# A change to a kernel

A Trainium2 kernel in raw Bass. Each change is traced through the code before it is run; then its result is given, and at the end why.

## The inputs

From the reference program:

~~~python
kernel_name = 'mk_lm_tower_d1_tok_ids512_r4_daef56'
~~~

The reference program's inputs, by name, type and shape:

~~~text
x: int32 [16, 256]
fside_BS_position: float32 [16, 256]
L0_tok_embeddings: float32 [3072, 128]
L0_tok_centers: float32 [3072]
L0_tok_log_variances: float32 [3072]
L0_attn_W_DQ: float32 [128, 64]
L0_attn_W_UQ: float32 [64, 256]
L0_attn_W_QR: float32 [64, 256]
L0_attn_W_DKV: float32 [128, 128]
L0_attn_W_UK: float32 [128, 64]
L0_attn_W_UV: float32 [128, 128]
L0_attn_W_KR: float32 [128, 64]
L0_attn_W_VR: float32 [128, 512]
L0_attn_W_O: float32 [512, 128]
L0_attn_q_ln_w: float32 [64]
L0_attn_kv_ln_w: float32 [128]
L0_attn_q_head_norm_w: float32 [64]
L0_attn_k_head_norm_w: float32 [64]
L0_ffn_w1: float32 [64, 128, 256]
L0_ffn_b1: float32 [64, 256]
L0_ffn_w2: float32 [64, 256, 128]
L0_ffn_b2: float32 [64, 128]
L0_ffn_router_w: float32 [128, 64]
L0_ffn_router_b: float32 [64]
~~~

## The kernel

This version passes the check below. Parts that the changes do not touch are left out, as marked.

~~~python
from contextlib import ExitStack
from dataclasses import dataclass
import numpy as np
import concourse.bass as bass
from concourse import mybir
F32 = mybir.dt.float32
F32R = mybir.dt.float32r
I32 = mybir.dt.int32
ACT = mybir.ActivationFunctionType
ALU = mybir.AluOpType
AX = mybir.AxisListType
P = 128
BATCH, SEQ, DIM = 16, 256, 128
TOKENS = BATCH * SEQ
# ... lines 15 to 19 left out
HEADS, KV, HD, DN, DR = 8, 2, 64, 32, 32
GROUP = HEADS // KV
LQ, LKV = 64, 128
EXPERTS, HIDDEN, ACTIVE = 64, 256, 42
DROPPED = EXPERTS - ACTIVE
# ... lines 25 to 28 left out
GT = 512
GROUPS = 4
SWEEP_TOKENS = GROUPS * GT
SWEEPS = TOKENS // SWEEP_TOKENS
WRING = 4
SPLIT_EARLY = 2
EARLY = GROUPS
NORM_PARTS = (slice(0, 16), slice(16, 24), slice(24, 32))
ROUNDS_OF_CHOICE = [(taken, op) for taken in range(0, DROPPED, 8) for op in ("max", "marks", "take")
                    if op != "marks" or DROPPED - taken < 8]
PARTS = 2
BLOCKS = 24
# ... lines 41 to 48 left out
HRING = 3
# ... lines 50 to 55 left out
LOW_AT, MIDDLE_AT, HIGH_AT = 34816, 53760, 135680
LATE_AT, TABLE_AT = 201984, 214272
def after(eng, sem, value):
    if not isinstance(value, int) or value > 0:
        eng.wait_ge(sem, value)
def hold(eng, sem, value):
    eng.wait_ge(sem, value)
    if not isinstance(value, int):
# ... lines 64 to 83 left out
def in_range(t, n):
    return not isinstance(t, int) or 0 <= t < n
def lm_tower(nc, tok, pos, emb, centers, logvar, w_dq, w_uq, w_qr, w_dkv, w_uk, w_uv, w_kr, w_vr, w_o,
# ... lines 87 to 92 left out
    with ExitStack() as whole:
# ... lines 94 to 101 left out
        rstd = keep("rstd", [P, TILES])
        ones = keep("ones", [P, P])
        with ExitStack() as attention:
# ... lines 105 to 125 left out
            mixed = part("mixed", [P, HRING, QUAD, DIM])
# ... lines 127 to 130 left out
            with ExitStack() as tower:
                flag = tower.enter_context(nc.sbuf_tensor("flag", [1, 1], I32))
                e = embed_buffers(nc, tower)
                npos = tower.enter_context(nc.sbuf_tensor("npos", [P, TILES], F32))
# ... lines 135 to 137 left out
                spent, flag_of = embed_by_block(nc, tok, pos, centers, logvar, emb, e, ident, ones, ones_row, causal,
                                                npos, wsum, rsum, source, flag, by_slot, mixed, mixed_rows, stored,
# ... lines 140 to 143 left out
            with ExitStack() as mid:
# ... lines 145 to 151 left out
                neg_max = mid.enter_context(nc.sbuf_tensor("neg_max", [P, 4, HEADS], F32))
                rowsum = mid.enter_context(nc.sbuf_tensor("rowsum", [P, 4, HEADS], F32))
# ... lines 154 to 156 left out
                tile_copied = mid.enter_context(nc.semaphore("tile_copied"))
                low = Place(nc, LOW_AT)
                middle = Place(nc, MIDDLE_AT)
                high = Place(nc, HIGH_AT)
                f = expert_buffers(nc, mid, low, high)
# ... lines 162 to 164 left out
                comb_t = middle("comb_t", [EXPERTS, TOKENS])
                gelu_out = high("gelu_out", [P, 4, HIDDEN // P, GT])
                weighed = high("weighed", [P, 2, GT])
                y_sum = high("y_sum", [P, SWEEPS, GROUPS, GT])
                loader = ExpertLoads(f, comb_t, comb_rows, w1, b1, w2, b2)
                def make_router(ps_x, ps_l, ps_c):
                    return routing(nc, mid, Place(nc, middle.at), high, ps_x, ps_l, ps_c, h, ident, ones_row,
                                   router_rev, router_b_rev, mv, rstd, x_hi, x_lo, comb_t, y_sum, f, b_t)
                last_heads = front(nc, block, mid, h, ident, ones, w, w_loaded, wsum, rsum, source, late_s, late_in,
                                   e["table"], mixed, mixed_rows, stored, rows_back, qk, v_all, rms, rms_ready, res_added, tile_copied)
# ... lines 175 to 177 left out
                route(block, router, qk_normed, y_ready, mv_copied, comb_t, comb_rows, f, loader)
                experts(nc, block, mid, middle, high, h, ident, x_hi, x_lo, f, loader, b_t, gelu_out, weighed, y_sum,
                        router, out)
def load_attention(sp, w, loaded, w_dq, w_uq, w_qr, w_dkv, w_uk, w_uv, w_kr, w_vr, w_o, q_ln, kv_ln, q_hn, k_hn,
# ... lines 182 to 195 left out
    for g in range(KV):
        heads_of = slice(g * GROUP, (g + 1) * GROUP)
        cols = slice(heads_of.start * DN, heads_of.stop * DN)
# ... lines 199 to 202 left out
        for lat in (slice(0, LQ), slice(LQ, 2 * LQ)):
            load(w["q_in"][lat, :, g, 0:DN], w_uq[:, cols].rearrange("k (j n) -> k j n", n=DN))
            load(w["q_in"][lat, :, g, DN:HD], w_qr[:, cols].rearrange("k (j n) -> k j n", n=DR))
# ... lines 206 to 227 left out
def store_mixed(sp, mixed, rows, i, stored):
    sp.dma_start(rows[slot_rows(0, i), :].rearrange("(p s) d -> p s d", p=P), mixed[:, i % HRING]
                 ).then_inc(stored[i % HRING], 16)
def embed_by_block(nc, tok, pos, centers, logvar, emb, e, ident, ones, ones_row, causal, npos, wsum, rsum, source, flag,
                   by_slot, mixed, mixed_rows, stored, scattered, late_s, late_in, load_weights):
    QUADS = TILES // QUAD
    table = e["table"]
    with ExitStack() as ctx:
        def sb(name, shape, dt=F32):
            return ctx.enter_context(nc.sbuf_tensor("b_" + name, shape, dt))
        def sem(name):
            handle = ctx.enter_context(nc.semaphore("b_" + name))
            numbers.append(handle.num)
            return handle
# ... lines 242 to 285 left out
        ps_b = ctx.enter_context(nc.psum_tensor("b_ps_b", [P, 512], F32))
# ... lines 287 to 333 left out
        def _(sp):
# ... lines 335 to 352 left out
            for i in range(LOADS_OF_HALF):
                sp.wait_ge(mixed_copied, i + 1)
                store_mixed(sp, mixed, mixed_rows[0], i, stored)
# ... lines 356 to 392 left out
        def _(act):
            act.wait_ge(blocks_in, 32)
            act.activation(block_exp[:], blocks[:, 1, :], ACT.Exp, scale=-1.0).then_inc(block_expd, 1)
            def squares(q):
# ... lines 397 to 399 left out
                for k in range(QUAD):
                    t = q * QUAD + k
                    last = act.activation(square[:, q % 2, k, :], of_tile(q, k)[:, 0:P], ACT.Square,
                                          bias=npos[:, t:t + 1])
# ... lines 404 to 412 left out
            def copy_mixed(i):
# ... lines 414 to 416 left out
                act.activation(mixed[:, i % HRING].rearrange("p s d -> p (s d)"), ps_mixed[:], ACT.Copy
# ... lines 418 to 432 left out
        def _(dve):
# ... lines 434 to 531 left out
            low, high, weakest = (over_tiles(ps_b[:, edges_at][:, k * BLOCKS:(k + 1) * BLOCKS]) for k in range(3))
            position = over_blocks(tokpos[:, 1, :])
            dve.tensor_tensor(far[:], low, position, ALU.subtract)
            link(dve.tensor_tensor(beyond[:], position, high, ALU.subtract))
# ... lines 536 to 551 left out
        def _(pe):
# ... lines 553 to 582 left out
            def mix(i):
                pe.wait_ge(copied, i + 1)
                after(pe, mixed_copied, i)
                for s in range(QUAD):
                    last = pe.matmul(ps_mixed[:, s * DIM:(s + 1) * DIM], gauss_t[:, i % 2, s * P:(s + 1) * P],
                                     table[:, i * QUAD + s, :], start=True, stop=True)
                last.then_inc(mixed_ready, 1)
            pe.wait_ge(table_in, 16)
            turn(0)
            for i in range(LOADS_OF_HALF):
# ... lines 593 to 598 left out
                mix(i)
# ... lines 600 to 602 left out
def embed_general(nc, block, signals, e, h, ident, npos, wsum_out, rsum_out, source, mixed_rows, stored, flag_of, spent):
# ... lines 604 to 606 left out
    with ExitStack() as ctx:
        def sb(name, shape, dt=F32):
            return ctx.enter_context(nc.sbuf_tensor("g_" + name, shape, dt))
        def sem(name):
            return signals.enter_context(nc.semaphore("g_" + name))
# ... lines 612 to 640 left out
        def _(act):
            def square(t, r):
                if in_range(t, TILES):
                    after(act, chosen, t - (RING - 1))
                    act.activation(z[:, r, :], cent[:], ACT.Square, bias=npos[:, bass.ds(t, 1)]).then_inc(squared, 1)
# ... lines 646 to 659 left out
            def body(act):
                act.activation(neg_prec[:], neg_prec[:], ACT.Exp, scale=-1.0).then_inc(prec_exp, 1)
# ... lines 662 to 683 left out
        def _(dve):
# ... lines 685 to 696 left out
            def step(t, r):
# ... lines 698 to 706 left out
                if not isinstance(t, int) or t >= 3:
# ... lines 708 to 744 left out
def front(nc, block, signals, h, ident, ones, w, w_loaded, wsum, rsum, source, late_s, late_in, table, mixed,
# ... lines 746 to 758 left out
    with ExitStack() as ctx:
        def sb(name, shape, dt=F32):
            return ctx.enter_context(nc.sbuf_tensor("p_" + name, shape, dt))
        def sem(name):
            return signals.enter_context(nc.semaphore("p_" + name))
# ... lines 764 to 769 left out
        rstd = sb("rstd", [P, 2, QUAD])
        shift = sb("shift", [P, 2, QUAD])
        warm = sb("warm", [P, 1])
        halves = sb("halves", [P, 2])
        xn = sb("xn", [P, QUAD, DIM])
# ... lines 775 to 804 left out
        ln_ready = sem("ln_ready")
# ... lines 806 to 855 left out
        def _(sp):
            for i in range(LOADS_OF_HALF):
                sp.wait_ge(late_copied, i + 1)
                store_mixed(sp, mixed, mixed_rows[1], i, stored)
# ... lines 860 to 871 left out
        def _(act):
# ... lines 873 to 876 left out
            def norm_x(q):
                if in_range(q, QUADS):
                    act.wait_ge(ln_ready, q + 1)
                    after(act, x_turned, q)
                    for k in range(QUAD):
                        last = act.activation(xn[:, k, :], h[:, q * QUAD + k, :], ACT.Identity,
                                              scale=rstd[:, q % 2, k:k + 1], bias=shift[:, q % 2, k:k + 1])
                    last.then_inc(x_normed, 1)
            def copy_x(q):
                if in_range(q, QUADS):
                    act.wait_ge(x_turned, q + 1)
                    act.activation(x_t[:, q % 2], ps_xkv[:], ACT.Copy).then_inc(x_copied, 1)
# ... lines 889 to 900 left out
            def copy_tile(n):
                if in_range(n, TILES):
# ... lines 903 to 910 left out
                    act.activation(qk[:, t, HEADS:NH, 0:DN], k_nope, ACT.Copy, scale=rms_of)
                    act.activation(qk[:, t, HEADS:NH, DN:HD], k_rope, ACT.Copy)
                    act.activation(v_all[:, t, :], ps_rkv[:, b, RES_COLS:RES_COLS + KV_COLS][:, V_AT], ACT.Copy,
                                   scale=rms_of).then_inc(tile_copied, 1)
# ... lines 915 to 919 left out
            def copy_late_mixed(i):
                act.wait_ge(late_mixed, i + 1)
                act.wait_ge(stored[i % HRING], 16 * (STORES_OF_HALF + i // HRING))
                act.activation(mixed[:, i % HRING].rearrange("p s d -> p (s d)"), ps_rkv[:, 1 + i % 2, :], ACT.Copy
# ... lines 924 to 926 left out
            for i in range(LOADS_OF_HALF):
# ... lines 928 to 932 left out
                if i == LOADS_OF_HALF - 1:
                    copy_x(0)
# ... lines 935 to 937 left out
            for s in range(QUADS + 1):
# ... lines 939 to 946 left out
                copy_x(s + 1)
# ... lines 948 to 952 left out
        def _(dve):
# ... lines 954 to 966 left out
            def deviations(q):
                if in_range(q, QUADS):
                    b = q % 2
                    dve.wait_ge(x_rooted, q + 1)
                    link(dve.reciprocal(rstd[:, b], x_root[:, b]))
                    dve.scalar_tensor_tensor(out=shift[:, b], in0=mean_var[:, b, :, 0], scalar=-1.0, in1=rstd[:, b],
                                             op0=ALU.mult, op1=ALU.mult).then_inc(ln_ready, 1)
# ... lines 974 to 1046 left out
        def _(pe):
# ... lines 1048 to 1070 left out
            def turn_x(q):
                if in_range(q, QUADS):
                    pe.wait_ge(x_normed, q + 1)
                    after(pe, c_copied, q)
                    for k in range(QUAD):
                        last = pe.transpose(ps_xkv[:, k * P:(k + 1) * P], xn[:, k, :], ident[:])
                    last.then_inc(x_turned, 1)
# ... lines 1078 to 1116 left out
            for i in range(LOADS_OF_HALF):
                if i + 1 < LOADS_OF_HALF:
                    turn_late(i + 1)
                else:
                    turn_x(0)
                mix_late(i)
            for s in range(QUADS + 1):
# ... lines 1124 to 1128 left out
                turn_x(s + 1)
# ... lines 1130 to 1137 left out
def attend(nc, block, signals, h, ident, causal, w_out, k_scale, qk, v_all, rms, rms_ready, res_added, tile_copied, qkn, v_s, q_t,
           k_t, neg_max, rowsum, rinv, mv, make_router, last_head_sums, last_head_roots, last_head_rms):
    UNITS = 2 * BATCH
    FIRST_EXPS = 5
    LAST = UNITS + 1
    with ExitStack() as ctx:
        def sb(name, shape, dt=F32):
            return ctx.enter_context(nc.sbuf_tensor(name, shape, dt))
        def sem(name):
            return signals.enter_context(nc.semaphore(name))
        sm = sb("sm", [P, 4, HEADS, SEQ])
        p_t = sb("p_t", [P, 2, HEADS, P])
# ... lines 1150 to 1158 left out
        router = make_router(banks_s[0:2], banks_s[2:4], banks_p)
# ... lines 1160 to 1171 left out
        p_turned = sem("p_turned")
        p_copied = sem("p_copied")
        mixed = sem("mixed")
# ... lines 1175 to 1180 left out
        def blocks_before(u, r):
            whole = u // 2 if isinstance(u, int) else (u - r % 2) // 2
# ... lines 1183 to 1192 left out
        def _(act):
            def copy_k(u, r):
                if in_range(u, UNITS):
                    q, s = r % 2, r // 2 % 2
                    act.wait_ge(k_turned, u + 1)
                    act.activation(k_t[:, s, q * P:(q + 1) * P], ps_ko[:, 0, :], ACT.Copy, scale=k_scale[:, 0:1]
                                   ).then_inc(k_copied, 1)
            def copy_p(u, r, k):
                if in_range(u, UNITS):
                    act.wait_ge(p_turned, blocks_before(u, r) + k + 1)
                    act.activation(p_t[:, k], ps_p[:], ACT.Copy).then_inc(p_copied, 1)
            def exps(u, r, heads_of):
                if in_range(u, UNITS):
# ... lines 1206 to 1208 left out
                    for n in heads_of:
                        last = act.activation(sm[:, r, n, 0:keys], sm[:, r, n, 0:keys], ACT.Exp,
                                              bias=neg_max[:, r, n:n + 1], accum_out=rowsum[:, r, n:n + 1])
# ... lines 1212 to 1217 left out
            def step(u, r):
                copy_p(u - 4, r, 0)
# ... lines 1220 to 1223 left out
                if r % 2:
                    copy_p(u - 4, r, 1)
                exps(u - 1, (r - 1) % 4, range(0, FIRST_EXPS))
                if isinstance(u, int) and u == 0:
                    last_head_roots(act)
            copy_k(0, 0)
            all_steps(act, step)
            copy_p(UNITS - 3, 1, 0)
            exps(UNITS - 1, 3, range(FIRST_EXPS, HEADS))
            copy_mv(UNITS - 8)
# ... lines 1234 to 1246 stand in the diff
        @block.gpsimd
        def _(pool):
            def norm_qk(u, r):
                if in_range(u, UNITS):
                    after(pool, q_turned, u - 1)
                    pool.tensor_tensor(qkn[:, r % 2], qk[:, u], rms[:, bass.ds(u, 1), :]
                                       .rearrange("p a n -> p (a n)").unsqueeze(2).broadcast_to([P, NH, HD]),
                                       ALU.mult).then_inc(qk_normed, 1)
            def copy_v(u, r):
                if in_range(u, UNITS):
                    q, s = r % 2, r // 2 % 2
                    after(pool, mixed, u - 2 - q)
# ... lines 1259 to 1266 left out
            def step(u, r):
# ... lines 1268 to 1270 left out
                if isinstance(u, int) and u == UNITS - 1:
                    pool.wait_ge(mv_copied, NORM_PARTS[0].stop // 4)
                    router.roots(pool, 0)
# ... lines 1274 to 1279 left out
            router.split_bias(pool)
            norm_p(UNITS - 1, 3)
            copy_v(UNITS - 1, 3)
            router.low_x(pool, 0)
            router.low_x(pool, 1)
            pool.wait_ge(mv_copied, NORM_PARTS[1].stop // 4)
            router.roots(pool, 1)
            router.norm_late(pool, 4)
            router.norm_late(pool, 5)
            router.low_x(pool, 2)
            router.weigh_early(pool, 0)
            router.low_x(pool, 3)
            pool.wait_ge(mv_copied, NORM_PARTS[2].stop // 4)
            router.roots(pool, 2)
            router.norm_late(pool, 6)
            router.norm_late(pool, 7)
        @block.vector
        def _(dve):
# ... lines 1298 to 1301 left out
            def copy_o(u):
                if in_range(u, UNITS):
                    dve.wait_ge(mixed, u + 1)
# ... lines 1305 to 1322 left out
            def maximum(u, r):
                if in_range(u, UNITS):
                    dve.wait_ge(masked, u + 1)
                    dve.tensor_reduce(neg_max[:, r, :], sm[:, r, :, 0:(r % 2 + 1) * P], AX.X, ALU.max, negate=True
                                      ).then_inc(max_ready, 1)
# ... lines 1328 to 1331 left out
            def statistics(u, slot):
                if in_range(u, UNITS):
                    hold(dve, y_added, u + 1)
                    if not isinstance(u, int) or u > 0:
# ... lines 1336 to 1341 left out
            def step(u, r):
                copy_o(u - 5)
                copy_q(u, r)
                maximum(u - 1, (r - 1) % 4)
# ... lines 1346 to 1352 left out
                    statistics(u - 5, (r - 5) % 4)
                if isinstance(u, int) and u == 0:
                    last_head_sums(dve)
                if isinstance(u, int) and u == 1:
                    last_head_rms(dve)
# ... lines 1358 to 1384 stand in the diff
            add_y(UNITS - 1)
            statistics(UNITS - 1, 3)
        @block.tensor
        def _(pe):
            def project_out(u):
# ... lines 1390 to 1395 left out
            def turn_p(u, r, k):
                if in_range(u, UNITS):
                    if k == 0:
                        pe.wait_ge(p_normed, u + 1)
                    after(pe, p_copied, blocks_before(u, r) + k)
                    for n in range(HEADS):
                        last = pe.transpose(ps_p[:, n, :], sm[:, r, n, k * P:(k + 1) * P], ident[:])
                    last.then_inc(p_turned, 1)
# ... lines 1404 to 1418 left out
            def mix(u, r):
                if in_range(u, UNITS):
                    q, s = r % 2, r // 2 % 2
                    if in_range(u + 5, UNITS):
                        pe.wait_ge(k_copied, u + 6)
                    else:
                        pe.wait_ge(o_copied, u)
                    pe.wait_ge(v_ready, u + 1)
                    for k in range(q + 1):
                        pe.wait_ge(p_copied, blocks_before(u, r) + k + 1)
                        for g in range(KV):
                            at = slice(g * HD, (g + 1) * HD)
                            last = pe.matmul(ps_ko[at, :, :].rearrange("p j q -> p (j q)"), v_s[:, s, k, at],
                                             p_t[:, k, g * GROUP:(g + 1) * GROUP, :].rearrange("p j q -> p (j q)"),
                                             start=(k == 0), stop=(k == q))
                    last.then_inc(mixed, 1)
# ... lines 1435 to 1445 left out
            def step(u, r):
                v = u - 4
                turn_p(v, r, 0)
                turn_k(u + 1, (r + 1) % 4)
                score(u, r)
                if r % 2:
                    turn_p(v, r, 1)
                project_out(u - 5)
                mix(v, r)
# ... lines 1455 to 1459 left out
            all_steps(pe, step)
            turn_p(UNITS - 3, 1, 0)
            project_out(UNITS - 4)
            pe.wait_ge(masked, UNITS)
            router.turn_x(pe, 0)
# ... lines 1465 to 1477 stand in the diff
            mix(UNITS - 1, 3)
            project_out(UNITS - 1)
        return router, qk_normed, y_ready, mv_copied
class Place:
    def __init__(self, nc, at):
# ... lines 1483 to 1487 left out
        handle = self.nc.alloc_sbuf_tensor_at(name, shape, dt, offset=self.at)
        self.at = self.at + (size + 31) // 32 * 32
        return handle
@dataclass
class Routing:
# ... lines 1493 to 1498 stand in the diff
    first_exps: object
    second_exps: object
# ... lines 1501 to 1506 stand in the diff
    choose_rounds: object
    choose_round: object
    choose_end: object
    copy_b1: object
    turn_x: object
    logit: object
    turn_b1: object
    turn_comb: object
    hi_ready: object
    x_used: object
    exp_one: object
    b1_copied: object
    comb_copied: object
def routing(nc, signals, sb, lasting, ps_x, ps_l, ps_c, h, ident, ones_row, router_rev, router_b_rev, mv, rstd, x_hi,
            x_lo, comb_t, y_sum, f, b_t):
    QT = GT // P
# ... lines 1523 to 1529 stand in the diff
    rb = sb("rb", [1, EXPERTS])
    rb_hi = sb("rb_hi", [1, EXPERTS], F32R)
    rb_lo = sb("rb_lo", [1, EXPERTS], F32R)
    ones_r = sb("ones_r", [1, P], F32R)
    xn = sb("r_xn", [P, XN, QT, DIM])
    x_s = sb("x_s", [P, 2, GT])
    neg_max = sb("r_neg_max", [P, 2, QT])
    e1 = sb("e1", [P, 2, QT, EXPERTS])
    s1 = sb("s1", [P, 2, QT])
    r1 = sb("r1", [P, QT])
    neg_p_early = sb("neg_p", [P, 2, QT, EXPERTS])
    e2_early = sb("e2", [P, 2, QT, EXPERTS])
    comb = lasting("comb", [P, 2, QT, EXPERTS])
    left = lasting("left", [P, QT, EXPERTS])
    low = lasting("low", [P, QT, 8])
    top = lasting("top", [P, 2, QT, EXPERTS])
    s2 = lasting("s2", [P, QT])
    r2 = lasting("r2", [P, 2, QT])
    power = lasting("r_power", [P, TILES])
    var_eps = lasting("r_var_eps", [P, TILES])
    neg_mean = lasting("r_neg_mean", [P, TILES])
    shift = lasting("r_shift", [P, TILES])
    half_group = QT * EXPERTS
    loads = sem("r_loads")
    bias_step = sem("r_bias_step")
    bias_ready = sem("r_bias_ready")
# ... lines 1556 to 1561 stand in the diff
    hi_ready = sem("hi_ready")
    x_used = sem("x_used")
    logits = sem("logits")
    max_ready = sem("r_max_ready")
    exp_one = sem("exp_one")
    p_step = sem("p_step")
# ... lines 1568 to 1572 left out
    comb_turned = sem("comb_turned")
    comb_copied = sem("comb_copied")
    b1_turned = sem("b1_turned")
    b1_copied = sem("b1_copied")
    def cols(q):
        return slice(q * GT, (q + 1) * GT)
    def kept(early, group, q):
        if q < EARLY:
            return early[:, q % 2]
        at = slice((q - EARLY) % 2 * half_group, ((q - EARLY) % 2 + 1) * half_group)
        return y_sum[:, SWEEPS - 1, group + (q - EARLY) // 2, at].rearrange("p (k e) -> p k e", k=QT)
# ... lines 1584 to 1587 left out
    def spread(of_tile):
        return of_tile.unsqueeze(2).broadcast_to([P, QT, EXPERTS])
    def load_router(sp):
        sp.dma_start(rw[:], router_rev).then_inc(loads, 16)
        sp.dma_start(rb[:], router_b_rev.rearrange("(a n) -> a n", a=1)).then_inc(loads, 16)
    def split_bias(pool):
# ... lines 1594 to 1598 left out
    def roots(pool, part):
        at = NORM_PARTS[part]
        pool.memset(power[:, at], -0.5)
        pool.tensor_scalar(neg_mean[:, at], mv[:, at, 0], -1.0, None, ALU.mult)
        pool.tensor_scalar(var_eps[:, at], mv[:, at, 1], LN_EPS, None, ALU.add).then_inc(root_step, 1)
        pool.wait_ge(root_step, 2 * part + 1)
# ... lines 1605 to 1617 stand in the diff
        pool.wait_ge(turned, q - XN + 1)
        for k in range(QT):
            t = q * QT + k
            last = pool.tensor_scalar(xn[:, q % XN, k, :], h[:, t, :], rstd[:, t:t + 1], shift[:, t:t + 1], ALU.mult,
                                      ALU.add)
        last.then_inc(normed_late, 1)
    def copy_x(act, q):
        if in_range(q, QUADS):
            b = q % 2
            act.wait_ge(turned, q + 1)
            after(act, x_used, q - 1)
            act.activation(x_s[:, b], ps_x[b], ACT.Copy).then_inc(x_copied, 1)
            act.activation(x_hi[:, cols(q)], ps_x[b], ACT.Copy).then_inc(hi_ready, 1)
    def first_exps(act, q):
        if in_range(q, QUADS):
            b = q % 2
            act.wait_ge(max_ready, q + 1)
            for k in range(QT):
                last = act.activation(e1[:, b, k, :], ps_l[b][:, k * EXPERTS:(k + 1) * EXPERTS], ACT.Exp,
                                      bias=neg_max[:, b, k:k + 1], accum_out=s1[:, b, k:k + 1])
            last.then_inc(exp_one, 1)
    def second_exps(act, q):
        if in_range(q, QUADS):
            act.wait_ge(p_ready, q + 1)
            act.activation(e2(q), neg_p(q), ACT.Exp, scale=-1.0).then_inc(exp_two, 1)
    def weigh_early(pool, q):
        b = q % 2
        pool.wait_ge(r2_ready, q + 1)
        after(pool, comb_turned, q - 1)
        pool.tensor_tensor(comb[:, b], top[:, b], spread(r2[:, b]), ALU.mult).then_inc(comb_ready, 1)
    def weigh(act, q):
        if in_range(q, QUADS):
            b = q % 2
            act.wait_ge(r2_ready, q + 1)
            after(act, comb_turned, q - 1)
            for k in range(QT):
                last = act.activation(comb[:, b, k, :], top[:, b, k, :], ACT.Copy, scale=r2[:, b, k:k + 1])
            last.then_inc(comb_ready, 1)
    def copy_comb(act, q):
# ... lines 1657 to 1662 stand in the diff
                           ).then_inc(x_used, 1)
    def maximum(dve, q):
        if in_range(q, QUADS):
            b = q % 2
            dve.wait_ge(logits, q + 1)
            dve.tensor_reduce(neg_max[:, b], ps_l[b][:, 0:QT * EXPERTS].rearrange("p (k e) -> p k e", k=QT),
                              AX.X, ALU.max, negate=True).then_inc(max_ready, 1)
    def probabilities(dve, q):
        if in_range(q, QUADS):
            b = q % 2
            dve.wait_ge(exp_one, q + 1)
            dve.reciprocal(r1[:], s1[:, b]).then_inc(p_step, 1)
            dve.wait_ge(p_step, q + 1)
            dve.scalar_tensor_tensor(out=neg_p(q), in0=e1[:, b], scalar=-1.0, in1=spread(r1[:]), op0=ALU.mult,
                                     op1=ALU.mult).then_inc(p_ready, 1)
    def choose_round(dve, q, n):
        taken, op = ROUNDS_OF_CHOICE[n]
        before = q * (2 * len(ROUNDS_OF_CHOICE) + 2)
# ... lines 1681 to 1684 left out
        for half, tiles in enumerate((range(0, QT // 2), range(QT // 2, QT))):
# ... lines 1686 to 1695 left out
    def choose_end(dve, q):
        b, rounds = q % 2, len(ROUNDS_OF_CHOICE)
        before = q * (2 * rounds + 2)
        dve.wait_ge(top_step, before + 2 * rounds)
        dve.wait_ge(exp_two, q + 1)
        dve.scalar_tensor_tensor(out=top[:, b], in0=left[:], scalar=MARK, in1=e2(q), op0=ALU.is_gt,
                                 op1=ALU.mult).then_inc(top_step, 1)
        dve.wait_ge(top_step, before + 2 * rounds + 1)
        dve.tensor_reduce(s2[:], top[:, b], AX.X, ALU.add).then_inc(top_step, 1)
        dve.wait_ge(top_step, before + 2 * rounds + 2)
        dve.reciprocal(r2[:, b], s2[:]).then_inc(r2_ready, 1)
    def choose_rounds(dve, q, first, stop):
        for n in range(first, stop):
            choose_round(dve, q, n)
    def copy_b1(dve):
        dve.wait_ge(b1_turned, 1)
        dve.tensor_copy(b_t[:], ps_c[1][:, 0:(HC + 1) * EXPERTS].rearrange("p (c e) -> p c e", c=HC + 1)
                        ).then_inc(b1_copied, 1)
    def turn_x(pe, q):
# ... lines 1715 to 1722 stand in the diff
            last.then_inc(turned, 1)
    def logit(pe, q):
        if in_range(q, QUADS):
            b = q % 2
            pe.wait_ge(bias_ready, 1)
            after(pe, exp_one, q - 1)
            for n, part in enumerate((rb_hi, rb_lo)):
                pe.matmul(ps_l[b][:, 0:QT * EXPERTS], ones_r[:],
                          part[:].unsqueeze(1).broadcast_to([1, QT, EXPERTS]), start=(n == 0), stop=False)
            pe.wait_ge(x_copied, q + 1)
            for k in range(QT):
                last = pe.matmul(ps_l[b][:, k * EXPERTS:(k + 1) * EXPERTS], x_s[:, b, k * P:(k + 1) * P], rw[:],
                                 start=False, stop=(k == QT - 1))
            last.then_inc(logits, 1)
    def turn_b1(pe):
        pe.wait_ge(f["b1_in"], 16)
        pe.wait_ge(f["b2_in"], 16)
        for c in range(HC):
            pe.transpose(ps_c[1][:, c * EXPERTS:(c + 1) * EXPERTS], f["b1_rows"][:, c * P:(c + 1) * P],
                         ident[0:EXPERTS, 0:EXPERTS])
        last = pe.transpose(ps_c[1][:, HC * EXPERTS:(HC + 1) * EXPERTS], f["b2_rows"][:], ident[0:EXPERTS, 0:EXPERTS])
        last.then_inc(b1_turned, 1)
    def turn_comb(pe, q):
        if in_range(q, QUADS):
            after(pe, comb_copied, q - 1)
            pe.wait_ge(comb_ready, q + 1)
# ... lines 1749 to 1756 stand in the diff
    @block.sync
    def _(sp):
        sp.wait_ge(qk_normed, TILES)
        router.load_router(sp)
        loader.biases(sp)
        sp.wait_ge(y_ready, TILES)
        for r in range(WRING):
            loader.weights(sp, r, r)
        for q in range(EARLY):
            loader.write_rows(sp, router, q)
            sp.wait_ge(f["rows_out"], 16 * (q + 1))
            for r in range(WRING):
                loader.first_row(sp, r, q)
# ... lines 1770 to 1789 stand in the diff
        router.second_exps(act, 7)
    @block.gpsimd
    def _(pool):
        def early_weights(r):
            round_weights(pool, f, r, r, 32)
            rest_of_weights(pool, f, r, f["hi_copied"], r + 1)
        early_weights(0)
        router.weigh_early(pool, 1)
        router.low_x(pool, 4)
        early_weights(1)
        router.low_x(pool, 5)
        router.weigh_early(pool, 2)
        router.low_x(pool, 6)
        router.low_x(pool, 7)
        router.weigh_early(pool, 3)
# ... lines 1805 to 1848 stand in the diff
    return {
        "w_raw": low("w_raw", [P, WRING, 2, HIDDEN]),
        "w_hi": low("w_hi", [P, WRING, 2, HIDDEN], F32R),
        "w_lo": high("w_lo", [P, WRING, 2, HIDDEN], F32R),
        "c_row": high("c_row", [P, WRING, SWEEP_TOKENS]),
# ... lines 1854 to 1865 left out
class ExpertLoads:
    def __init__(self, f, comb_t, comb_rows, w1, b1, w2, b2):
        self.f, self.comb_t, self.comb_rows, self.w1, self.b1, self.w2, self.b2 = f, comb_t, comb_rows, w1, b1, w2, b2
# ... lines 1869 to 1876 left out
    def write_rows(self, sp, router, q):
        at = slice(q * GT, (q + 1) * GT)
        sp.wait_ge(router.comb_copied, q + 1)
        sp.dma_start(self.comb_rows[:, at], self.comb_t[:, at]).then_inc(self.f["rows_out"], 16)
# ... lines 1881 to 1894 left out
def experts(nc, block, signals, middle, high, h, ident, x_hi, x_lo, f, loader, b_t, gelu_out, weighed, y_sum, router,
            out):
    LAG = 4
    RING = LAG
    GELUS = 4
    YS = 2
    STEPS = GROUPS * EXPERTS
    BODY = GROUPS * WRING
    ROUNDS = EXPERTS // WRING
    BODIES = STEPS // BODY
# ... lines 1905 to 1907 left out
    with ExitStack() as ctx:
        def sem(name):
            return signals.enter_context(nc.semaphore(name))
# ... lines 1911 to 1913 left out
        warm = high("f_warm", [P, 1])
# ... lines 1915 to 1919 left out
        hi_ready = sem("g_hi_ready")
# ... lines 1921 to 1927 left out
        QUADS_OF_ROUTE = TOKENS // GT
        LATE_CHOICES = QUADS_OF_ROUTE - EARLY
        WOVEN = 2 * LATE_CHOICES + 2
        y_tokens = out.rearrange("b s d -> (b s) d").rearrange("(w t p) d -> w p t d", w=SWEEPS, p=P)
        def quad_of(i):
            return EARLY + (i - 3) // 2 if isinstance(i, int) and i % 2 and 3 <= i < WOVEN else None
        def bodies(eng, w, step):
            if w == 0:
                for i in range(1, WOVEN):
                    for r in range(BODY):
                        step(i, r)
            with eng.Fori(1 if w else WOVEN, BODIES if w < SWEEPS - 1 else BODIES - 1) as i:
                for r in range(BODY):
                    step(i, r)
            if w == SWEEPS - 1:
                for r in range(BODY):
                    step(BODIES - 1, r)
        @block.sync
        def _(sp):
# ... lines 1947 to 1957 left out
            for i in range(1, WOVEN + 1):
                for r in range(WRING):
                    load(0, i * WRING + r, r)
                if i >= 4 and i % 2 == 0:
                    loader.write_rows(sp, router, EARLY + (i - 4) // 2)
            with sp.Fori(WOVEN + 1, ROUNDS) as i:
# ... lines 1964 to 1966 left out
            for w in range(1, SWEEPS):
                with sp.Fori(0, ROUNDS) as i:
# ... lines 1969 to 1974 left out
        def _(pool):
            def add(w, s, r):
                g = r % GROUPS
                pool.wait_ge(weigh_done, w * STEPS + s + 1)
                if not isinstance(s, int) or s >= 2 * GROUPS:
# ... lines 1980 to 1982 left out
            def rest(E, r):
                if in_range(E, SWEEPS * EXPERTS):
                    rest_of_weights(pool, f, r, f["hi_rounded"], E - (SPLIT_EARLY - 1))
            def step(w, i, r):
                if r % GROUPS == 2:
                    rest(w * EXPERTS + i * WRING + r // GROUPS + 3, (r // GROUPS + 3) % WRING)
                add(w, i * BODY + r, r)
            rest(SPLIT_EARLY, SPLIT_EARLY)
            for w in range(SWEEPS):
                for r in range(BODY):
                    if r >= GROUPS:
                        step(w, 0, r)
                    elif r == 2:
                        rest(w * EXPERTS + 3, 3)
                with pool.Fori(1, BODIES if w < SWEEPS - 1 else BODIES - 1) as i:
                    for r in range(BODY):
                        step(w, i, r)
            for r in range(BODY):
                step(SWEEPS - 1, BODIES - 1, r)
        @block.scalar
        def _(act):
            def gelu(S, e, r):
                if not isinstance(S, int) or S >= GELUS:
                    act.wait_ge(lo_ready, S - (GELUS - 1))
                hold(act, hidden, S + 1)
                for c in range(HC):
                    last = act.activation(gelu_out[:, r % GELUS, c, :], ps_h[:, r % 2, c, :], ACT.Gelu,
                                          bias=b_t[:, c, bass.ds(e, 1)])
                last.then_inc(gelu_done, 1)
            def high(S, r):
                if not isinstance(S, int) or S >= 0:
                    act.wait_ge(gelu_done, S + 1)
                    if not isinstance(S, int) or S >= RING:
                        act.wait_ge(summed, S - (RING - 1))
                    act.activation(g_hi[:, r % RING], gelu_out[:, r % GELUS], ACT.Copy).then_inc(hi_ready, 1)
            def round_ahead(E, r, loaded):
                if in_range(E, SWEEPS * EXPERTS):
                    act.wait_ge(f["w_in"][r], loaded)
                    if not isinstance(E, int) or E >= WRING:
                        act.wait_ge(summed, (E - (WRING - 1)) * GROUPS)
                    act.activation(f["w_hi"][:, r], f["w_raw"][:, r], ACT.Copy).then_inc(f["hi_rounded"], 1)
            def step(w, i, r):
                S, e = w * STEPS + i * BODY + r, i * WRING + r // GROUPS
# ... lines 2026 to 2038 stand in the diff
            act.wait_ge(router.b1_copied, 1)
            for w in range(SWEEPS):
                for r in range(BODY):
                    step(w, 0, r)
                bodies(act, w, lambda i, r: step(w, i, r))
            high(SWEEPS * STEPS - 1, BODY - 1)
        @block.vector
        def _(dve):
            def weigh(w, i, r):
                s, g, k = i * BODY + r, r % GROUPS, r // GROUPS
                S = w * STEPS + s
                if w == 0 and isinstance(i, int) and i == 0:
                    if k == 0:
                        dve.wait_ge(f["first_in"][g], 16 * WRING)
                elif g == 0:
                    dve.wait_ge(row_in[k], (w * ROUNDS + i) * 16)
                if isinstance(s, int) and s < GROUPS:
                    to = y_sum[:, w, g, :]
                else:
                    to = weighed[:, r % 2, :]
                    if not isinstance(s, int) or s >= GROUPS + 2:
                        dve.wait_ge(added, w * ADDS + s - (GROUPS + 1))
                    elif w:
                        dve.wait_ge(added, w * ADDS)
                dve.wait_ge(summed, S + 1)
# ... lines 2064 to 2067 left out
            def low(S, r):
                if not isinstance(S, int) or 0 <= S < SWEEPS * STEPS:
                    dve.wait_ge(hi_ready, S + 1)
# ... lines 2071 to 2077 left out
            def step(w, i, r):
                weigh(w, i, r)
                low(w * STEPS + i * BODY + r + 2, (r + 2) % BODY)
                if w == 0 and isinstance(i, int) and 1 <= i < WOVEN - 1 and r % GROUPS == 1:
                    q, n = EARLY + (i - 1) // 2, (i - 1) % 2 * WRING + r // GROUPS
                    if n < len(ROUNDS_OF_CHOICE):
                        router.choose_round(dve, q, n)
                    else:
                        router.choose_end(dve, q)
# ... lines 2087 to 2089 left out
            for w in range(SWEEPS):
                for r in range(BODY):
# ... lines 2092 to 2098 left out
        def _(pe):
            def tokens(w, g):
                return slice(w * SWEEP_TOKENS + g * GT, w * SWEEP_TOKENS + (g + 1) * GT)
            def first(S, e, w, r, reuse):
# ... lines 2103 to 2105 left out
                if reuse:
                    pe.wait_ge(gelu_done, S - 1)
# ... lines 2108 to 2114 left out
            def second(S, r, reuse):
                k, slot, to = r // GROUPS, r % RING, ps_y[:, r % YS, :]
                pe.wait_ge(lo_ready, S + 1)
                if reuse:
                    pe.wait_ge(weigh_done, S - (YS - 1))
# ... lines 2120 to 2125 left out
            def pair(w, i, r):
                at = w * STEPS + i * BODY
                second(at + (r - LAG), (r - LAG) % BODY, True)
                first(at + r, w * EXPERTS + i * WRING + r // GROUPS, w, r, True)
            def turn_y(w, g):
                n = w * GROUPS + g
                if n < 2:
                    pe.wait_ge(router.comb_copied, QUADS_OF_ROUTE)
                else:
                    pe.wait_ge(y_added, n - 1)
                pe.wait_ge(added, (w + 1) * ADDS - (GROUPS - 1) + g)
# ... lines 2137 to 2152 stand in the diff
                if w == 0:
                    for i in range(1, WOVEN):
                        for r in range(BODY):
                            pair(w, i, r)
                            if quad_of(i) and r == 6:
                                router.turn_comb(pe, quad_of(i))
                with pe.Fori(1 if w else WOVEN, BODIES) as i:
                    for r in range(BODY):
                        pair(w, i, r)
            for r in range(LAG):
                second(SWEEPS * STEPS - LAG + r, BODY - LAG + r, True)
# ... lines 2164 to 2201 left out
~~~

## The check

Each version is built for the chip and then run in the instruction-level simulator with its race detector on. The run must end, and the outputs must be finite and agree with the reference within bounds. A version can fail by a data race, a semaphore race, a deadlock, NaN or inf, wrong values, a read of memory that it has not written, or a refusal by the build. The simulator fills memory that was never written with NaN and refuses most reads of bytes that still belong to an earlier tile.

## Change 1, to the kernel above

~~~diff
--- before.py
+++ after.py
@@ -1234,13 +1234,15 @@
             copy_p(UNITS - 3, 1, 1)
             router.copy_x(act, 0)
             router.copy_x(act, 1)
+            router.norm(act, 2)
             copy_p(UNITS - 2, 2, 0)
             router.first_exps(act, 0)
+            copy_p(UNITS - 1, 3, 0)
+            router.norm(act, 3)
             router.copy_x(act, 2)
-            copy_p(UNITS - 1, 3, 0)
-            router.second_exps(act, 0)
             router.first_exps(act, 1)
             copy_p(UNITS - 1, 3, 1)
+            router.second_exps(act, 0)
             router.copy_x(act, 3)
             router.second_exps(act, 1)
             copy_mv(UNITS - 4)
@@ -1358,27 +1360,25 @@
             all_steps(dve, step)
             copy_o(UNITS - 4)
             statistics(UNITS - 5, 3)
-            router.norm(dve, 0)
-            router.norm(dve, 1)
+            router.norm_early(dve, 0)
+            router.norm_early(dve, 1)
             invert(UNITS - 1, 3)
             add_y(UNITS - 4)
             statistics(UNITS - 4, 0)
-            router.norm(dve, 2)
-            router.norm(dve, 3)
             copy_o(UNITS - 3)
             router.maximum(dve, 0)
             add_y(UNITS - 3)
             statistics(UNITS - 3, 1)
             router.probabilities(dve, 0)
-            router.choose_rounds(dve, 0, 0, 2)
+            router.choose_rounds(dve, 0, 0, 1)
+            router.maximum(dve, 1)
             copy_o(UNITS - 2)
-            router.choose_rounds(dve, 0, 2, 4)
-            router.maximum(dve, 1)
-            router.choose_rounds(dve, 0, 4, 5)
-            router.probabilities(dve, 1)
+            router.choose_rounds(dve, 0, 1, 3)
             add_y(UNITS - 2)
             statistics(UNITS - 2, 2)
-            router.choose_rounds(dve, 0, 5, len(ROUNDS_OF_CHOICE))
+            router.choose_rounds(dve, 0, 3, 4)
+            router.probabilities(dve, 1)
+            router.choose_rounds(dve, 0, 4, len(ROUNDS_OF_CHOICE))
             router.choose_end(dve, 0)
             copy_o(UNITS - 1)
             router.choose_rounds(dve, 1, 0, 2)
@@ -1465,13 +1465,13 @@
             turn_p(UNITS - 3, 1, 1)
             router.turn_x(pe, 1)
             mix(UNITS - 3, 1)
+            turn_p(UNITS - 2, 2, 0)
             router.logit(pe, 0)
-            turn_p(UNITS - 2, 2, 0)
             project_out(UNITS - 3)
+            router.logit(pe, 1)
+            turn_p(UNITS - 1, 3, 0)
+            mix(UNITS - 2, 2)
             router.turn_x(pe, 2)
-            mix(UNITS - 2, 2)
-            turn_p(UNITS - 1, 3, 0)
-            router.logit(pe, 1)
             turn_p(UNITS - 1, 3, 1)
             project_out(UNITS - 2)
             router.turn_x(pe, 3)
@@ -1493,6 +1493,7 @@
     load_router: object
     split_bias: object
     roots: object
+    norm_early: object
     norm: object
     norm_late: object
     copy_x: object
@@ -1501,6 +1502,7 @@
     weigh_early: object
     weigh: object
     copy_comb: object
+    copy_comb_early: object
     low_x: object
     maximum: object
     probabilities: object
@@ -1523,7 +1525,8 @@
     QUADS = TILES // QT
     HC = HIDDEN // P
     XN = 4
-    ON_VECTOR = 4
+    ON_VECTOR = 2
+    ON_SCALAR = 2
     def sem(name):
         return signals.enter_context(nc.semaphore(name))
     rw = sb("rw", [P, EXPERTS])
@@ -1556,6 +1559,7 @@
     root_step = sem("r_root_step")
     ln_ready = sem("r_ln_ready")
     normed = sem("r_normed")
+    normed_scalar = sem("r_normed_scalar")
     normed_late = sem("r_normed_late")
     turned = sem("r_turned")
     x_copied = sem("r_x_copied")
@@ -1605,13 +1609,20 @@
         pool.tensor_tensor(rstd[:, at], var_eps[:, at], power[:, at], ALU.pow).then_inc(root_step, 1)
         pool.wait_ge(root_step, 2 * part + 2)
         pool.tensor_tensor(shift[:, at], neg_mean[:, at], rstd[:, at], ALU.mult).then_inc(ln_ready, 1)
-    def norm(dve, q):
+    def norm_early(dve, q):
         dve.wait_ge(ln_ready, 1)
         for k in range(QT):
             t = q * QT + k
             last = dve.tensor_scalar(xn[:, q % XN, k, :], h[:, t, :], rstd[:, t:t + 1], shift[:, t:t + 1], ALU.mult,
                                      ALU.add)
         last.then_inc(normed, 1)
+    def norm(act, q):
+        act.wait_ge(ln_ready, 1)
+        for k in range(QT):
+            t = q * QT + k
+            last = act.activation(xn[:, q % XN, k, :], h[:, t, :], ACT.Identity, scale=rstd[:, t:t + 1],
+                                  bias=shift[:, t:t + 1])
+        last.then_inc(normed_scalar, 1)
     def norm_late(pool, q):
         part = next(n for n, at in enumerate(NORM_PARTS) if at.start <= q * QT < at.stop)
         pool.wait_ge(ln_ready, part + 1)
@@ -1657,6 +1668,9 @@
         if in_range(q, QUADS):
             act.wait_ge(comb_turned, q + 1)
             act.activation(comb_t[:, cols(q)], ps_c[q % 2][0:EXPERTS], ACT.Copy).then_inc(comb_copied, 1)
+    def copy_comb_early(dve, q):
+        dve.wait_ge(comb_turned, q + 1)
+        dve.tensor_copy(comb_t[:, cols(q)], ps_c[q % 2][0:EXPERTS]).then_inc(comb_copied, 1)
     def low_x(pool, q):
         pool.wait_ge(hi_ready, q + 1)
         pool.tensor_tensor(x_lo[:, cols(q)], x_s[:, q % 2], x_hi[:, cols(q)].bitcast(F32), ALU.subtract
@@ -1715,8 +1729,10 @@
         if in_range(q, QUADS):
             if q < ON_VECTOR:
                 pe.wait_ge(normed, q + 1)
+            elif q < ON_VECTOR + ON_SCALAR:
+                pe.wait_ge(normed_scalar, q - ON_VECTOR + 1)
             else:
-                pe.wait_ge(normed_late, q - ON_VECTOR + 1)
+                pe.wait_ge(normed_late, q - (ON_VECTOR + ON_SCALAR) + 1)
             after(pe, hi_ready, q - 1)
             for k in range(QT):
                 last = pe.transpose(ps_x[q % 2][:, k * P:(k + 1) * P], xn[:, q % XN, k, :], ident[:])
@@ -1749,8 +1765,8 @@
             for k in range(QT):
                 last = pe.transpose(ps_c[q % 2][0:EXPERTS, k * P:(k + 1) * P], comb[:, q % 2, k, :], ident[:])
             last.then_inc(comb_turned, 1)
-    return Routing(load_router, split_bias, roots, norm, norm_late, copy_x, first_exps, second_exps, weigh_early, weigh,
-                   copy_comb, low_x, maximum, probabilities, choose_rounds, choose_round, choose_end, copy_b1, turn_x,
+    return Routing(load_router, split_bias, roots, norm_early, norm, norm_late, copy_x, first_exps, second_exps,
+                   weigh_early, weigh, copy_comb, copy_comb_early, low_x, maximum, probabilities, choose_rounds, choose_round, choose_end, copy_b1, turn_x,
                    logit, turn_b1, turn_comb, hi_ready, x_used, exp_one, b1_copied, comb_copied)
 def route(block, router, qk_normed, y_ready, mv_copied, comb_t, comb_rows, f, loader):
     ROUNDS = len(ROUNDS_OF_CHOICE)
@@ -1770,20 +1786,19 @@
     @block.scalar
     def _(act):
         router.first_exps(act, 2)
+        router.copy_x(act, 4)
         router.second_exps(act, 2)
-        router.copy_x(act, 4)
         router.first_exps(act, 3)
-        router.copy_comb(act, 0)
         router.copy_x(act, 5)
         router.second_exps(act, 3)
+        router.copy_comb(act, 0)
         router.first_exps(act, 4)
-        router.copy_comb(act, 1)
         router.copy_x(act, 6)
         router.second_exps(act, 4)
         router.first_exps(act, 5)
         router.copy_x(act, 7)
+        router.copy_comb(act, 1)
         router.second_exps(act, 5)
-        router.copy_comb(act, 2)
         router.first_exps(act, 6)
         router.second_exps(act, 6)
         router.first_exps(act, 7)
@@ -1805,44 +1820,47 @@
     @block.vector
     def _(dve):
         router.maximum(dve, 2)
+        router.choose_rounds(dve, 1, 2, 4)
         router.probabilities(dve, 2)
-        router.choose_rounds(dve, 1, 2, 4)
         router.maximum(dve, 3)
         router.choose_rounds(dve, 1, 4, ROUNDS)
         router.choose_end(dve, 1)
         router.probabilities(dve, 3)
         router.copy_b1(dve)
-        router.choose_rounds(dve, 2, 0, 4)
+        router.choose_rounds(dve, 2, 0, 2)
         router.maximum(dve, 4)
-        router.choose_rounds(dve, 2, 4, ROUNDS)
-        router.choose_end(dve, 2)
+        router.choose_rounds(dve, 2, 2, 4)
         router.probabilities(dve, 4)
         router.maximum(dve, 5)
-        router.choose_rounds(dve, 3, 0, 4)
+        router.choose_rounds(dve, 2, 4, ROUNDS)
         router.probabilities(dve, 5)
+        router.choose_end(dve, 2)
         router.maximum(dve, 6)
-        router.choose_rounds(dve, 3, 4, ROUNDS)
-        router.choose_end(dve, 3)
+        router.choose_rounds(dve, 3, 0, 1)
         router.probabilities(dve, 6)
         router.maximum(dve, 7)
+        router.choose_rounds(dve, 3, 1, 3)
         router.probabilities(dve, 7)
+        router.copy_comb_early(dve, 2)
+        router.choose_rounds(dve, 3, 3, ROUNDS)
+        router.choose_end(dve, 3)
     @block.tensor
     def _(pe):
         router.logit(pe, 2)
         router.turn_b1(pe)
         router.turn_x(pe, 4)
         router.logit(pe, 3)
+        router.turn_x(pe, 5)
         router.turn_comb(pe, 0)
-        router.turn_x(pe, 5)
         router.logit(pe, 4)
+        router.turn_x(pe, 6)
         pe.wait_ge(router.b1_copied, 1)
-        router.turn_comb(pe, 1)
-        router.turn_x(pe, 6)
         router.logit(pe, 5)
         router.turn_x(pe, 7)
+        router.turn_comb(pe, 1)
         router.logit(pe, 6)
+        router.logit(pe, 7)
         router.turn_comb(pe, 2)
-        router.logit(pe, 7)
 def expert_buffers(nc, ctx, low, high):
     def sem(name):
         return ctx.enter_context(nc.semaphore(name))
@@ -2026,13 +2044,18 @@
                 gelu(S, e, r)
                 if w == 0 and quad_of(i) and r == 2:
                     router.weigh(act, quad_of(i))
-                if r % GROUPS == 1:
+                if r % GROUPS == 1 and not (isinstance(S, int) and S < LAG):
                     ahead = r // GROUPS + SPLIT_EARLY
                     round_ahead(w * EXPERTS + i * WRING + ahead, ahead % WRING,
                                 (w * ROUNDS + i + ahead // WRING) * 32 + 32)
-                high(S - 1, (r - 1) % BODY)
-                if isinstance(S, int) and S == 1:
+                if isinstance(S, int) and S < LAG:
+                    high(S, r)
+                elif not isinstance(S, int) or S > LAG:
+                    high(S - 1, (r - 1) % BODY)
+                if isinstance(S, int) and S == LAG - 2:
                     router.copy_comb(act, EARLY - 1)
+                if isinstance(S, int) and S == LAG:
+                    round_ahead(SPLIT_EARLY, SPLIT_EARLY, 32)
                 if w == 0 and quad_of(i) and r == 8:
                     router.copy_comb(act, quad_of(i))
             act.activation(warm[:], ident[:, 0:1], ACT.Gelu)
@@ -2137,16 +2160,17 @@
                 for t in range(GTILES):
                     last = pe.transpose(ps_t[:, g % 2, t * P:(t + 1) * P], y_sum[:, w, g, t * P:(t + 1) * P], ident[:])
                 last.then_inc(y_turned, 1)
-            pe.wait_ge(router.hi_ready, QUADS_OF_ROUTE)
-            pe.wait_ge(router.x_used, QUADS_OF_ROUTE)
-            pe.wait_ge(router.exp_one, QUADS_OF_ROUTE)
             for w in range(SWEEPS):
                 start = w * STEPS
                 for r in range(BODY):
+                    if w == 0 and r < 2:
+                        pe.wait_ge(router.x_used, (EARLY, QUADS_OF_ROUTE)[r])
+                    if w == 0 and r == LAG:
+                        pe.wait_ge(router.exp_one, QUADS_OF_ROUTE)
                     if w or r >= LAG:
                         second(start + r - LAG, (r - LAG) % BODY, w > 0 or r - LAG >= YS)
                     first(start + r, w * EXPERTS + r // GROUPS, w, r, w > 0 or r >= 2)
-                    if w == 0 and r == 1:
+                    if w == 0 and r == 2:
                         router.turn_comb(pe, EARLY - 1)
                     if w and GROUPS - 1 <= r < 2 * GROUPS - 1:
                         turn_y(w - 1, r - (GROUPS - 1))
~~~

### Trace

1. Hunks in order.
 - Scalar tail of `attend`: adds `norm(act, 2)` and `norm(act, 3)`, moves `copy_p(UNITS - 1, 3, 0)` and `second_exps(act, 0)`. Touches `xn`, `p_t`, `ps_p`, `e2`.
 - Vector tail: `norm` for quads 0, 1 becomes `norm_early`, quads 2, 3 leave, `maximum`, `probabilities` and choice rounds move.
 - Tensor tail: `logit(0)` goes behind `turn_p(UNITS - 2, 2, 0)`; `logit(1)` and `turn_p(UNITS - 1, 3, 0)` go ahead of `mix(UNITS - 2, 2)`. Touches `ps_p`, `ps_l`, `p_t`.
 - `Routing`/`routing`: `ON_VECTOR = 2`, `ON_SCALAR = 2`, semaphore `normed_scalar`, `copy_comb_early` on the vector engine, `turn_x` waits split three ways.
 - `route`: reorders scalar, vector and tensor queues; comb quad 2 is copied by the vector engine.
 - `experts` scalar: `high` runs at S for S < 4, `round_ahead(2)` moves from S = 1 to S = 4, comb copy 3 moves to S = 2.
 - `experts` tensor: three opening waits become `x_used` 4 at r = 0, 8 at r = 1, `exp_one` 8 at r = 4; `turn_comb(3)` moves to r = 2.

2. Semaphore counts for normalisation. Quads 0 and 1 wait `normed` 1 and 2; quads 2 and 3 wait `normed_scalar` 1 and 2; quad 4 waits `normed_late` 4 - 4 + 1 = 1. Each semaphore has one incrementing engine. Quads 2 and 3 are tiles 8 to 15, inside `NORM_PARTS[0]`, so `ln_ready` 1 suffices. The operands are legal: `activation` takes [P, 1] scale and bias, and `xn` slots 2 and 3 are first-time writes. The late norm of quad 6 into slot 2 waits `turned` 3, which follows the transpose of quad 2. Nothing open here.

3. Does any new order in the tail deadlock? Tensor order is now `turn_p(29,0)`, `project_out(28)`, `turn_x(0)`, `turn_p(29,1)`, `turn_x(1)`, `mix(29)`, `turn_p(30,0)`, `logit(0)`, `project_out(29)`, `logit(1)`, `turn_p(31,0)`, `mix(30)`, `turn_x(2)`, and so on. `logit(1)` needs `x_copied` 2, and both early `copy_x` calls stand before `norm(act, 2)`. `maximum(dve, 1)` needs `logits` 2; before it the vector engine runs `copy_o(29)` and `add_y(29)`, whose partners precede `logit(1)`. Scalar `first_exps(act, 0)` needs `maximum(dve, 0)`, reachable after `logit(0)` and `mix(29)`. `norm_p(31)` sits on gpsimd after `split_bias` and needs the inverse that the vector engine computes before `maximum(dve, 0)`. No cycle on the printed lines.

4. The moved `turn_p(31,0)`, seen from `ps_p`. It waits `after(pe, p_copied, blocks_before(u, r) + k)`, with k = 0: every block before unit 31 has been copied, unit 30's included. So the overwrite of `ps_p` is protected.

5. The same move, seen from `p_t`. The buffer is `sb("p_t", [P, 2, HEADS, P])`, indexed by k, not by unit. `copy_p(30, 2, 0)` writes `p_t[:, 0]`; `mix(30)` has q = 0, so its only trip k = 0 reads `p_t[:, 0, ...]`; `copy_p(31, 3, 0)` writes `p_t[:, 0]` again. What keeps the second write behind the read?
 `copy_p` has exactly one wait: `act.wait_ge(p_turned, blocks_before(u, r) + k + 1)`. Nothing in it waits on `mixed`. Its protection was positional: in `step`, `turn_p(v, r, 0)` follows the previous step's `mix`, and before the change the tail had `mix(UNITS - 2, 2)` and then `turn_p(UNITS - 1, 3, 0)`. Matmuls complete in program order, so the increment of `p_turned` by unit 31 proved that `mix(30)` had read slot 0.
 Now the tail is `turn_p(UNITS - 1, 3, 0)` and then `mix(UNITS - 2, 2)`. The increment of `p_turned` now stands ahead of the matmuls of `mix(30)` in the tensor queue.

6. Could another edge restore the order? The scalar queue between the two copies holds only `first_exps(act, 0)`, which waits `max_ready` 1. That comes from `maximum(dve, 0)`, after `copy_o(29)` and `logit(0)`; the chain reaches `mix(29)`, never `mix(30)`. `norm(act, 2)` waits only `ln_ready`. In the other direction, `mix(30)` waits `o_copied` 30, `v_ready` 31 and `p_copied` of unit 30's block; the first copy of `p_t[:, 0]` meets the last of these, so it is not held before or after `copy_p(31, 3, 0)`. The Trainium skill's architecture overview states that engines run in parallel and are ordered only by semaphores. The scalar write and the two matmuls' moving reads of `p_t[:, 0]` are therefore unordered: a write-after-read race on SBUF.

7. Slot 1, for comparison: `turn_p(31,1)` still follows `mix(30)`, and slot 1 was last read by `mix(29)`, earlier still on the tensor queue. That slot is safe; the fault is confined to k = 0.

8. Comb copies with two incrementing engines. Can the vector copy of quad 2 meet a wait meant for quad 1? The vector engine reaches `copy_comb_early(dve, 2)` after `probabilities(dve, 7)`, which waits `exp_one` 8; the scalar queue, strict FIFO, runs `copy_comb(act, 1)` ahead of `first_exps(act, 7)`. Copy 3 needs `comb_ready` 4, which needs `choose_end(dve, 3)`, behind copy 2 on the vector queue. The increments come in the order 0, 1, 2, 3, so this suspicion falls away.

9. `experts`. `high` runs for 0, 1, 2, 3 at S = 0 to 3, is skipped at S = 4, and does 4 at S = 5: each block once. `gelu` at S = 4 waits `lo_ready` 1, available by then. `round_ahead(2)` at S = 4 precedes the first use of expert 2 at S = 8. For the removed waits, `x_used` 8 implies `hi_ready` 8 through `low_x`. Which banks `ps_h` and `ps_y` alias lies in left-out lines, so the staged waits cannot be judged further; step 5 does not depend on them.

10. Weighing. The only established fault is the lost order between `mix(30)` reading `p_t[:, 0]` and `copy_p(31, 3, 0)` overwriting it. Both waits are fully printed and no path joins the two accesses. If the scalar engine wins, values also go wrong, but the race detector should report the unordered pair whatever the timing. A data race is the forecast.

Verdict before the run: it fails with a data race (chance of passing: 5 in 100).

### Result

The version failed with a data race.

~~~text
RaceCondition: Single-core race (core 0)
WRITE(p_t) without proper synchronization with prior op READ(p_t) which is PE instruction #1365, but this WRITE is only synchronized with PE instructions through #1364.
Prior Instruction I-5069 :  PE Matmult wait:S[p_copied]>=46 out=[dt.float32@ps_ko_set:[[512, 64], [1, 512]]] in=[dt.float32@p_t_set:[[2048, 128], [1, 512]], dt.float32@v_s_set+256:[[512, 128], [1, 64]]] start_tensor_calc=True stop_tensor_calc=True tile_size=(128, 64) tile_position=(0, 0) 
Current Instruction I-3539 : ACT Activation wait:S[p_turned]>=47 out=[dt.float32@p_t_set:[[2048, 128], [1, 1024]]] in=[dt.float32@ps_p_set:[[1024, 128], [1, 1024]], 0, 1, 0] func=ActivationFunctionType.Copy  update:S[p_copied]++1
~~~

## Trying a fix

Step 5 found it: I-5069 is `mix(UNITS - 2, 2)`, whose `p_copied` wait is 45 + 1 = 46; I-3539 is `copy_p(UNITS - 1, 3, 0)`, `p_turned` 47. PE #1364 ends unit 31's turn, #1365 reads `p_t`. The repair restores mix before turn, needing no semaphore.

~~~diff
--- before.py
+++ after.py
@@ -1470,6 +1470,6 @@
             project_out(UNITS - 3)
             router.logit(pe, 1)
+            mix(UNITS - 2, 2)
             turn_p(UNITS - 1, 3, 0)
-            mix(UNITS - 2, 2)
             router.turn_x(pe, 2)
             turn_p(UNITS - 1, 3, 1)
~~~

`p_turned` 47 now follows both matmuls of `mix(30)`, so the copy into slot 0 comes after their reads. No cycle arises: `mix(30)` needs `copy_o(29)`, `copy_v(30)` and `copy_p(30, 2, 0)`, none of which waits for unit 31's turn. `logit(1)` stays early. The remaining risk is a fault hidden until now, chiefly the staged `x_used` and `exp_one` waits in `experts`, since the bank layout is left out. A pass is likely. Chance of passing: 82 in 100.

The patched version passed the check.

The patched version passed the check, and so bears out the forecast; it was not run on a chip. The patch cures the fault: both reads of slot 0 now come before the increment that lets the copy start. It gives up one part of the change, unit 31's first turn ahead of `mix(UNITS - 2, 2)`; `logit(1)` stays early. Slot 1 needs no mending. The cause guessed at no left-out line. The claim that no cycle arises did rest in part on left-out lines of `copy_o` and `copy_v`; the run that ended settles it for the patched order.

## Why change 1 failed

When one engine overwrites a reused slot that another engine reads, the write has to be ordered after the slot's last read, directly or through a chain of waits that starts at an increment which the reading engine raises with that read, on a later compute instruction, or on or behind a drain. The rule comes from the code and the Trainium skill's architecture overview: engines run in parallel unless a semaphore orders them, and unsynchronised access to one memory is a real hazard. Before the change, queue order on the tensor engine, carried by `p_turned`, supplied it. With that order gone, a chip could mix overwritten probabilities (not run).

The trace in hindsight. The cause was reached. Step 5 decided it, and step 6 showed that no other edge joins the two accesses; both hold.

Recounted: `normed_late` 1, `turned` 3 and `lo_ready` 1 hold. The patched version keeps everything else of change 1, so in the simulator it settles the doubts of steps 3, 8 and 9: no deadlock in the patched order, no semaphore race among the comb copies, no race from the staged waits. Step 9 left the aliasing of `ps_h` and `ps_y` to unprinted lines, and step 3's account of the inverse rested on unprinted lines too.

To carry over. When instructions are reordered on one engine's queue, check whether a later increment there served as the only proof that an earlier read had finished, and which other engine's overwrite of a reused slot relied on it.
